# A change to a kernel

A Trainium2 kernel in raw Bass. Each change is traced through the code before it is run; then its result is given, and at the end why.

## The inputs

From the reference program:

~~~python
kernel_name = 'mk_gnn_preln_d1_gnn_r8_25a263'
_drawn_inputs = setup_inputs
def setup_inputs(seed: int=0):
    np.random.seed(seed)
    _w = jnp.asarray
    def _rec_inputs():
        import jax
        import jax.numpy as jnp
        _gk = jax.random.key(seed)
        x = -0.0001006 + 1 * jax.random.normal(jax.random.fold_in(_gk, 1), (6250, 96), jnp.float32)
        _s = jax.random.randint(jax.random.fold_in(_gk, 2), (100000,), 0, 6250, jnp.int32)
        _d = jax.random.randint(jax.random.fold_in(_gk, 3), (100000,), 0, 6250, jnp.int32)
        _loop = jnp.arange(6250, dtype=jnp.int32)
        src = jnp.concatenate([_s, _d, _loop])
        dst = jnp.concatenate([_d, _s, _loop])
        _o = jnp.argsort(dst, stable=True)
        src = src[_o]
        dst = dst[_o]
        edge_attr_96 = -4.21973e-05 + 0.999841 * jax.random.normal(jax.random.fold_in(_gk, 12), (206250, 96), jnp.float32)
        return (x, src, dst, edge_attr_96)
    x, src, dst, edge_attr_96 = _rec_inputs()
    def _L0_gnn_setup():
        import jax, jax.numpy as jnp
        import numpy as np
        N_NODES = 6250
        N_EDGES = 100000
        EMB = 96
        HID = 2 * EMB
        key = jax.random.key(seed)
        ks = jax.random.split(key, 8)
        h = jax.random.normal(ks[0], (N_NODES, EMB), dtype=jnp.float32)
        edge_attr = jax.random.normal(ks[1], (N_EDGES, EMB), dtype=jnp.float32)
        src = jax.random.randint(ks[2], (N_EDGES,), 0, N_NODES, dtype=jnp.int32)
        dst = jax.random.randint(ks[3], (N_EDGES,), 0, N_NODES, dtype=jnp.int32)
        W1 = jax.random.normal(ks[4], (EMB, HID), dtype=jnp.float32) * (1.0 / np.sqrt(EMB))
        b1 = jnp.zeros((HID,), dtype=jnp.float32)
        W2 = jax.random.normal(ks[5], (HID, EMB), dtype=jnp.float32) * (1.0 / np.sqrt(HID))
        b2 = jnp.zeros((EMB,), dtype=jnp.float32)
        eps = jnp.zeros((1,), dtype=jnp.float32)
        return {'h': h, 'edge_attr': edge_attr, 'src': src, 'dst': dst, 'W1': W1, 'b1': b1, 'W2': W2, 'b2': b2, 'eps': eps}
    _L0_gnn_all = _L0_gnn_setup()
    _L0_gnn_in = {k: v for k, v in _L0_gnn_all.items() if k in ('W1', 'b1', 'W2', 'b2', 'eps')}
    del _L0_gnn_all
    return {'x': x, 'src': src, 'dst': dst, 'edge_attr_96': edge_attr_96, 'L0_gnn_W1': _L0_gnn_in['W1'], 'L0_gnn_b1': _L0_gnn_in['b1'], 'L0_gnn_W2': _L0_gnn_in['W2'], 'L0_gnn_b2': _L0_gnn_in['b2'], 'L0_gnn_eps': _L0_gnn_in['eps']}
def setup_inputs(seed=0):
    import zlib
    import numpy as np
    out = dict(_drawn_inputs(seed))
    spreads = {'L0_gnn_b1': (0.0, 0.8), 'L0_gnn_b2': (0.0, 0.8)}
    factors = {}
    for name, (base, spread) in spreads.items():
        noise = np.random.default_rng([zlib.crc32(name.encode()), seed]).standard_normal(out[name].shape)
        drawn = base * np.exp(spread * noise) if base else spread * noise
        out[name] = jnp.asarray(drawn.astype(out[name].dtype))
    for name, factor in factors.items():
        out[name] = (out[name] * factor).astype(out[name].dtype)
    return out
~~~

## The kernel

This version passes the check below. Parts that the changes do not touch are left out, as marked.

~~~python
from contextlib import ExitStack
import concourse.bass as bass
from concourse import mybir
F32 = mybir.dt.float32
I32 = mybir.dt.int32
F16 = mybir.dt.float16
ALU = mybir.AluOpType
ACT = mybir.ActivationFunctionType
AX_X = mybir.AxisListType.X
P = 128
STEP = 32
TILE_NODES = 2
TPB = P // TILE_NODES
CHUNK = 16
CHUNKS = TPB // CHUNK
OCT = 8
OCTS = TPB // OCT
GROUP = 32
GROUPS = P // GROUP
GT = 10
TURN = 3
OBS = 4
WINS = 3
WINDOW = P // STEP
# ... lines 25 to 35 stand in the diff
def build(nc, x, src, dst, edge, w1, b1, w2, b2, eps, out):
    N, C = x.shape
    E = src.shape[0]
    H = w1.shape[1] // C
    NT = -(-N // P)
    NM = NT - GATHERED
    NLAST = N - (NT - 1) * P
    ZW = NT * TILE_NODES
    SAMPLES = -(-E // STEP)
    PAIRS = -(-NT // 2)
    MPAIRS = -(-NM // 2)
    GE = P * GT
    ELAST = E - GE
# ... lines 49 to 55 stand in the diff
    DREST = E - DP * DW
    assert 0 < DREST < DW and DW % STEP == 0 and P * DK >= SAMPLES + WINDOW
    LASTROW = SAMPLES
# ... lines 59 to 65 stand in the diff
        def pb(name, shape, dt=F32):
            return ctx.enter_context(nc.psum_tensor(name, shape, dt))
        def sem(name):
            return ctx.enter_context(nc.semaphore(name))
        keys_dram = nc.dram_tensor("packed_keys", [P * DK, STEP * 2], I32).ap()
        h_dram = nc.dram_tensor("h_rows", [NT * P, C], F32).ap()
        x_sb = sb("x_sb", [P, NT, C])
# ... lines 73 to 75 left out
        edge_home = sb("edges", [P, TURN, GROUPS, GT, C])
        edges = [edge_home[:, k, :, :, :] for k in range(TURN)]
        dst_sb = [sb(f"dst{k}", [P, GROUPS, GT], I32) for k in range(TURN)]
        gather_home = sb("gathered_edges", [P, 2, GROUPS, GT, C])
        gathered = [gather_home[:, k, :, :, :] for k in range(2)]
        gather_dst = [sb(f"gather_dst{k}", [P, GROUPS, GT], I32) for k in range(2)]
        gather_src = [sb(f"gather_src{k}", [P, GROUPS, GT], I32) for k in range(2)]
        z_home = sb("z", [P, CHUNKS, CHUNK, ZW], F16)
        lo_home = sb("lo_hot", [P, CHUNKS, CHUNK, P], F16)
        z = [z_home[:, k, :, :] for k in range(CHUNKS)]
        lo_hot = [lo_home[:, k, :, :] for k in range(CHUNKS)]
        hot = [sb(f"hot{k}", [P, GROUPS * GT, GROUP]) for k in range(3)]
        rel = [sb(f"rel{k}", [P, GROUPS, GT]) for k in range(3)]
# ... lines 89 to 93 left out
        scratch = [gathered[k].rearrange("p g t c -> p (g t c)").bitcast(I32) for k in range(2)]
        D = scratch[0][:, 0:DW + 1]
        S = scratch[1][:, 0:DW]
        steps = scratch[1][0:DP + 1, 0:DW]
        S_lo = scratch[1][:, DW:2 * DW]
        early = hot[2][:, :, :].rearrange("p t w -> p (t w)")
        bn = early[:, 0:6 * NT].rearrange("p (t s) -> p t s", s=6)
        picked = early[:, 6 * NT:6 * NT + 2 * GCOLS].rearrange("p (a q k) -> p a q k", a=2, k=2 * GROUPS)
# ... lines 102 to 130 left out
        xat = sb("xat", [P, GROUPS])
        xthr = sb("xthr", [P, GROUPS])
        xmask = sb("xmask", [P, GROUPS, GT])
        place_i = sb("place_i", [P, GT], I32)
        place = sb("place", [P, GT])
# ... lines 136 to 138 left out
        z_marks_i = sb("z_marks_i", [P, ZW], I32)
        z_marks = sb("z_marks", [P, ZW], F16)
        diff_i = sb("diff_i", [P, P], I32)
        ident = sb("ident", [P, P])
# ... lines 143 to 148 left out
        w1_sb = sb("w1_sb", [C, H, C])
        w2_sb = sb("w2_sb", [C, H, C])
        b1_sb = sb("b1_sb", [C, H])
        b2_sb = sb("b2_sb", [P, C])
        eps_sb = sb("eps_sb", [P, 1])
        agg = sb("agg", [P, 2 * C])
        aggT = sb("aggT", [C, P])
        hid = sb("hid", [C, H, P])
        ob = [sb(f"ob{k}", [P, C]) for k in range(OBS)]
        gather_agg = sb("gather_agg", [P, C])
        gather_aggT = sb("gather_aggT", [C, P])
        gather_hid = sb("gather_hid", [C, H, P])
        gather_ob = sb("gather_ob", [P, C])
# ... lines 162 to 164 left out
        agg_ps = [pb(f"agg_ps{k}", [P, 512]) for k in range(2)]
        mlp_ps = pb("mlp_ps", [P, 512])
        key_ps = pb("key_ps", [P, 512])
# ... lines 168 to 189 left out
        keep_ready = sem("keep_ready")
# ... lines 191 to 211 left out
        key_read = sem("key_read")
        z_ready = sem("z_ready")
        oct_done = sem("oct_done")
        oct_read = sem("oct_read")
# ... lines 216 to 219 left out
        edges_done = sem("edges_done")
        agg_done = sem("agg_done")
        sums_ready = sem("sums_ready")
        aggT_done = sem("aggT_done")
        aggT_ready = sem("aggT_ready")
        hid_done = sem("hid_done")
        hid_ready = sem("hid_ready")
        out_done = sem("out_done")
        out_ready = sem("out_ready")
# ... lines 229 to 231 left out
        gather_done = [sem(f"gather_done{k}") for k in range(2)]
        gather_rel = sem("gather_rel")
        gather_hot = sem("gather_hot")
        gather_summed = sem("gather_summed")
        gather_agg_read = sem("gather_agg_read")
        gather_aggT_done = sem("gather_aggT_done")
        gather_aggT_ready = sem("gather_aggT_ready")
        gather_hid_done = sem("gather_hid_done")
        gather_hid_ready = sem("gather_hid_ready")
        gather_out_done = sem("gather_out_done")
        gather_out_ready = sem("gather_out_ready")
# ... lines 243 to 260 left out
        g_aggT = sem("g_aggT_ready")
        g_hid_done = sem("g_hid_done")
        g_hid = sem("g_hid_ready")
        g_out_done = sem("g_out_done")
        g_out_ready = sem("g_out_ready")
        g_stored = sem("g_out_stored")
        ROWS = [slice(0, HALF), slice(HALF, NT)]
        def all_stored(engine):
            for k in range(OBS):
                engine.wait_ge(out_stored[k], 16 * len(range(k, NM, OBS)))
# ... lines 271 to 276 stand in the diff
        @block.sync
        def _(sp):
            sp.wait_ge(d_clear, 1)
            sp.dma_start(D[0:DP, :], bass.AP(dst.tensor, 0, [[DW, DP], [1, DW + 1]])).then_inc(d_in, 16)
            sp.dma_start(D[DP:DP + 1, 0:DREST], dst[DP * DW:E].rearrange("(o k) -> o k", o=1)).then_inc(d_in, 16)
# ... lines 282 to 284 left out
            sp.dma_start(x_sb[:, 0:HALF, :], x[0:HALF * P, :].rearrange("(t p) c -> p t c", p=P)).then_inc(x_in[0], 16)
            sp.dma_start(x_sb[:, HALF:NT - 1, :], x[HALF * P:(NT - 1) * P, :].rearrange("(t p) c -> p t c", p=P)).then_inc(x_in[1], 16)
            sp.wait_ge(x_clear, 1)
            sp.dma_start(x_sb[0:NLAST, NT - 1, :], x[(NT - 1) * P:N, :]).then_inc(x_in[1], 16)
# ... lines 289 to 291 left out
            with nc.allow_non_contiguous_dma(reason="bias of 192 values to columns"):
                sp.dma_start(b1_sb[:, :], b1.rearrange("(j c) -> c j", c=C)).then_inc(w_in, 16)
            sp.dma_start(w1_sb[:, :, :], w1.rearrange("k (j c) -> k j c", c=C)).then_inc(w_in, 16)
            sp.dma_start(w2_sb[:, :, :], w2.rearrange("(j k) c -> k j c", k=C)).then_inc(w_in, 16)
            sp.dma_start(b2_sb[:, :], b2.partition_broadcast(P)).then_inc(w_in, 16)
            sp.dma_start(eps_sb[:, :], eps.partition_broadcast(P)).then_inc(w_in, 16)
            def load(b):
                k = b % TURN
                for g in range(GROUPS):
                    e0 = sp.value_load(e_tab[0:1, b * GROUPS + g:b * GROUPS + g + 1], min_val=0, max_val=ELAST)
                    sp.dma_start(dst_sb[k][:, g, :], dst[bass.ds(e0, GE)].rearrange("(p t) -> p t", t=GT)).then_inc(ids_in[k], 16)
                    sp.dma_start(edge_rows(b)[:, g, :, :], edge[bass.ds(e0, GE), :].rearrange("(p t) c -> p t c", t=GT)).then_inc(edges_in[k], 16)
            def load_gathered(j):
                k = j % 2
                for g in range(GROUPS):
                    at = (NM + j) * GROUPS + g
                    e0 = sp.value_load(e_tab[0:1, at:at + 1], min_val=0, max_val=ELAST)
                    sp.dma_start(gather_src[k][:, g, :], src[bass.ds(e0, GE)].rearrange("(p t) -> p t", t=GT)).then_inc(gather_in[k], 16)
                    sp.dma_start(gathered[k][:, g, :, :], edge[bass.ds(e0, GE), :].rearrange("(p t) c -> p t c", t=GT)).then_inc(gather_in[k], 16)
                    sp.dma_start(gather_dst[k][:, g, :], dst[bass.ds(e0, GE)].rearrange("(p t) -> p t", t=GT)).then_inc(gather_ids_in[k], 16)
            def store(b):
                rows = min(P, N - b * P)
                sp.wait_ge(out_ready, b + 1)
                sp.dma_start(out[b * P:b * P + rows, :], ob[b % OBS][0:rows, :]).then_inc(out_stored[b % OBS], 16)
            def store_gathered(j):
                b = NM + j
                rows = min(P, N - b * P)
                sp.wait_ge(gather_out_ready, j + 1)
                sp.dma_start(out[b * P:b * P + rows, :], gather_ob[0:rows, :]).then_inc(gather_stored, 16)
# ... lines 321 to 333 left out
            for b in range(TURN, NM):
                sp.wait_ge(edges_done, b - TURN + 1)
# ... lines 336 to 338 left out
                if attached(b - TURN - 1) is not None and attached(b - TURN - 1) + 2 < GATHERED:
                    j = attached(b - TURN - 1)
                    sp.wait_ge(gather_summed, j + 1)
# ... lines 342 to 344 left out
                if attached(b - STORE_LAG) is not None:
                    store_gathered(attached(b - STORE_LAG))
            for b in range(NM - STORE_LAG, NM + 1):
                if attached(b) is not None and b >= NM - 1:
                    store_gathered(attached(b))
# ... lines 350 to 357 left out
            at = sp.alloc_register("edge_row")
# ... lines 359 to 365 left out
            def general_block(b, rows):
                with sp.Fori(0, passes) as r:
                    n = sp.snap(total_passes, min_val=0, max_val=NT * MAXR)
                    reached(g_edges_done, n)
                    for g in range(GROUPS):
# ... lines 371 to 374 left out
                        sp.dma_start(dst_sb[0][:, g, :], dst[bass.ds(e1, GE)].rearrange("(p t) -> p t", t=GT)).then_inc(g_ids_in, 16)
                        sp.dma_start(edges[0][:, g, :, :], edge[bass.ds(e1, GE), :].rearrange("(p t) c -> p t c", t=GT)).then_inc(g_edges_in, 16)
# ... lines 377 to 385 left out
        def _(pool):
            nc.gpsimd.iota(iota_i[:, :], [[1, P]], base=0, channel_multiplier=0).then_inc(iotas, 1)
            nc.gpsimd.iota(diff_i[:, :], [[1, P]], base=0, channel_multiplier=-1).then_inc(iotas, 1)
            nc.gpsimd.iota(z_marks_i[:, :], [[1, NT], [SPREAD, TILE_NODES]], base=0, channel_multiplier=0).then_inc(iotas, 1)
            nc.gpsimd.iota(base_i[:, :], [[SPREAD * TILE_NODES * P, PAIRS]], base=0, channel_multiplier=SPREAD * TILE_NODES).then_inc(iotas, 1)
            nc.gpsimd.iota(gbase_i[:, :], [[GROUP, GCOLS]], base=0, channel_multiplier=0).then_inc(iotas, 1)
            nc.gpsimd.iota(place_i[:, :], [[1, GT]], base=0, channel_multiplier=GT).then_inc(iotas, 1)
# ... lines 393 to 412 left out
            nc.gpsimd.tensor_scalar(eps_sb[:, :], eps_sb[:, :], 1.0, None, ALU.add).then_inc(eps_ready, 1)
            for k in range(2):
                pool.wait_ge(h_ready, k + 1)
                nc.gpsimd.tensor_tensor(x_sb[:, ROWS[k], :], x_sb[:, ROWS[k], :],
                                        b2_sb[:, :].rearrange("p (o c) -> p o c", o=1).broadcast_to([P, ROWS[k].stop - ROWS[k].start, C]),
                                        ALU.add).then_inc(bias_added, 1)
            fetched = WINS
            pool.wait_ge(h_stored, 32)
            for j in range(GATHERED):
                k = j % 2
                pool.wait_ge(gather_in[k], (j // 2 + 1) * (2 * 16 * GROUPS))
                for g in range(GROUPS):
                    for t in range(GT):
# ... lines 426 to 428 left out
                        nc.gpsimd.indirect_dma_start(
                            out=gathered[k][:, g, t, :], out_offset=None, in_=h_dram,
                            in_offset=bass.IndirectOffsetOnAxis(ap=gather_src[k][:, g, t:t + 1], axis=0),
                            compute_op=ALU.add).then_inc(gather_done[k], 16)
# ... lines 433 to 444 left out
            def general_block(b):
# ... lines 446 to 448 left out
                with pool.Fori(0, passes) as r:
# ... lines 450 to 452 left out
                    nc.gpsimd.tensor_scalar(xrow[:, :], xrow[:, :], 4.0, float(LASTROW), ALU.add, ALU.min).then_inc(g_row, 1)
# ... lines 454 to 459 left out
                    nc.gpsimd.tensor_scalar(keyT[0][:, :], win[0][:, :, 0], base[:, q:q + 1], 1.0 / SPREAD, ALU.subtract, ALU.mult).then_inc(g_keys, 1)
# ... lines 461 to 466 left out
        def _(v):
# ... lines 468 to 474 left out
            nc.vector.memset(x_sb[:, NT - 1, :], 0.0).then_inc(x_clear, 1)
# ... lines 476 to 489 left out
            def moments(t0, t1):
                for t in range(t0, t1):
                    last = nc.vector.bn_stats(bn[:, t, :], x_sb[:, t, :])
                return last
            def variance(k):
# ... lines 495 to 502 left out
                nc.vector.tensor_scalar(spread, spread, 1.0 / C, 1e-5, ALU.mult, ALU.add).then_inc(var_ready, 1)
# ... lines 504 to 526 left out
            nc.vector.tensor_copy(hist[:, :], key_ps[:, 0:PAIRS]).then_inc(hist_ready, 1)
            nc.vector.scalar_tensor_tensor(packed[:, :, 0], D[:, 0:DW], float(SPREAD), packed[:, :, 0], ALU.mult, ALU.add).then_inc(words_ready, 1)
            v.wait_ge(total_done, 1)
            nc.vector.tensor_copy(total, key_ps[0:PAIRS, P:2 * P]).then_inc(total_ready, 1)
# ... lines 531 to 550 left out
            nc.vector.tensor_copy(reach_row[:, :], key_ps[0:1, 2 * P:3 * P]).then_inc(spread_read, 1)
            normal(0)
            def pick(q):
# ... lines 554 to 556 left out
                nc.vector.tensor_scalar(keyT[q % 2][:, :], win[q % WINS][:, :, 0], base[:, q:q + 1], 1.0 / SPREAD, ALU.subtract, ALU.mult).then_inc(keys_ready, 1)
# ... lines 558 to 562 left out
            def passes_needed():
# ... lines 564 to 571 left out
                chain(nc.vector.tensor_scalar(need_i[:, 1:2], need[:, 1:2], float(GT * P // STEP) - 31.0, 31.0, ALU.subtract, ALU.max))
                nc.vector.tensor_scalar(need_i[:, 0:1], need_i[:, 0:1], 2, None, ALU.logical_shift_right)
                chain(nc.vector.tensor_scalar(need_i[:, 1:2], need_i[:, 1:2], 5, None, ALU.logical_shift_right))
                nc.vector.tensor_scalar(need[:, 3:4], keep[0:1, 0:1], -float(MAXR - 1), float(MAXR), ALU.mult, ALU.add)
                chain(nc.vector.tensor_copy(need[:, 0:2], need_i[:, 0:2]))
                chain(nc.vector.tensor_scalar(need[:, 0:1], need[:, 0:1], 1.0, 1.0, ALU.add, ALU.max))
# ... lines 578 to 580 left out
            def residual(k):
                v.wait_ge(eps_ready, 1)
                v.wait_ge(bias_added, k + 1)
                nc.vector.scalar_tensor_tensor(x_sb[:, ROWS[k], :], h_sb[:, ROWS[k], :], eps_sb[:, 0:1], x_sb[:, ROWS[k], :],
                                               ALU.mult, ALU.add).then_inc(res_ready, 1)
# ... lines 586 to 589 left out
            def keep_sorted():
                v.wait_ge(falls_done, 1)
                nc.vector.tensor_scalar(keep[:, :], mlp_ps[:, 2 * PAIRS:2 * PAIRS + 1], 0.0, None, ALU.is_equal).then_inc(keep_ready, 1)
            def relative(ids, at, buf, done, value):
                nc.vector.tensor_tensor(rel[buf][:, :, :], ids[:, :, :],
                                        gbase[:, at].rearrange("p (g o) -> p g o", o=1).broadcast_to([P, GROUPS, GT]),
                                        ALU.subtract).then_inc(done, 1)
                v.wait_ge(done, value)
            def compare(buf):
                return nc.vector.tensor_tensor(
                    hot[buf][:, :, :],
                    iota_w[:, :].rearrange("p (o w) -> p o w", o=1).broadcast_to([P, GROUPS * GT, GROUP]),
                    rel[buf][:, :, :].rearrange("p g (t o) -> p (g t) o", o=1).broadcast_to([P, GROUPS * GT, GROUP]), ALU.is_equal)
            def edge_hots(b):
                v.wait_ge(ids_in[b % TURN], (b // TURN + 1) * (16 * GROUPS))
                if b >= 2:
                    v.wait_ge(edges_done, b - 1)
                relative(dst_sb[b % TURN], slice(b * GROUPS, (b + 1) * GROUPS), b % 2, rel_ready, b + 1)
                compare(b % 2).then_inc(hot_ready, 1)
            def chunk(b, c):
                at = TPB * (b % 2) + CHUNK * c
                if b >= 1:
                    v.wait_ge(oct_done, b * OCTS + (2 * c + 2 - OCTS))
                one_hots(z[c], key2[b // 2 % 2][:, 0, at:at + CHUNK, :], z_marks, CHUNK, ZW)
                one_hots(lo_hot[c], key2[b // 2 % 2][:, 1, at:at + CHUNK, :], iota_z, CHUNK, P).then_inc(z_ready, 1)
            def finish(b):
                v.wait_ge(out_done, b + 1)
                if b >= OBS:
                    v.wait_ge(out_stored[b % OBS], 16 * (b // OBS))
                nc.vector.tensor_tensor(ob[b % OBS][:, :], x_sb[:, b, :], mlp_ps[:, OUT_AT:OUT_AT + C], ALU.add).then_inc(out_ready, 1)
            def gathered_hots(j):
                v.wait_ge(gather_ids_in[j % 2], (j // 2 + 1) * (16 * GROUPS))
                if j >= 1:
                    v.wait_ge(gather_summed, j)
                relative(gather_dst[j % 2], slice((NM + j) * GROUPS, (NM + j + 1) * GROUPS), 2, gather_rel, j + 1)
                compare(2).then_inc(gather_hot, 1)
            def finish_gathered(j):
# ... lines 627 to 633 stand in the diff
                    low_part(0)
                    residual(0)
                    low_part(1)
                    residual(1)
                v.wait_ge(key_read, b // 2 + 1)
                edge_hots(b)
# ... lines 640 to 667 stand in the diff
            v.reg_mov(total_passes, 0)
            value = v.alloc_register("vector_wait_value")
            def reached(signal, count):
                v.reg_mov(value, count)
                v.wait_ge(need_ready, 1)
                v.wait_ge(signal, value)
            REL_OPS = 4
            def general_block(b):
                groups = bass.ds(b * GROUPS, GROUPS)
                reached(g_edges_done, v.snap(total_passes, min_val=0, max_val=NT * MAXR))
                nc.vector.tensor_scalar(xat[:, :], e_raw[:, groups], float(ELAST + GE), None, ALU.subtract)
                with v.Fori(0, passes):
                    n = v.snap(total_passes, min_val=0, max_val=NT * MAXR)
                    reached(g_edges_done, n)
                    reached(g_ids_in, (n + 1) * (16 * GROUPS))
                    relative(dst_sb[0], groups, 0, g_rel, n * REL_OPS + 1)
                    nc.vector.tensor_scalar(xat[:, :], xat[:, :], float(GE), None, ALU.add).then_inc(g_rel, 1)
                    v.wait_ge(g_rel, n * REL_OPS + 2)
                    nc.vector.tensor_tensor(xmask[:, :, :],
                                            place[:, :].rearrange("p (o t) -> p o t", o=1).broadcast_to([P, GROUPS, GT]),
                                            xat[:, :].rearrange("p (g o) -> p g o", o=1).broadcast_to([P, GROUPS, GT]),
                                            ALU.is_lt).then_inc(g_rel, 1)
                    v.wait_ge(g_rel, n * REL_OPS + 3)
                    nc.vector.scalar_tensor_tensor(rel[0][:, :, :], xmask[:, :, :], 1e6, rel[0][:, :, :],
                                                   ALU.mult, ALU.add).then_inc(g_rel, 1)
# ... lines 693 to 695 left out
                    v.wait_ge(g_oct_done, n * OCTS)
                    for c in range(CHUNKS):
                        one_hots(z[c], key2[0][:, 0, CHUNK * c:CHUNK * (c + 1), :], z_marks, CHUNK, ZW)
# ... lines 699 to 701 left out
                reached(g_out_done, b + 1)
                nc.vector.tensor_tensor(ob[0][:, :], x_sb[:, bass.ds(b, 1), :].rearrange("p o c -> p (o c)"),
                                        mlp_ps[:, OUT_AT:OUT_AT + C], ALU.add).then_inc(g_out_ready, 1)
# ... lines 705 to 709 left out
        def _(act):
            def copy_keys(out, first, tiles):
                return nc.scalar.activation(
                    out[:, :, 0:tiles, :],
                    key_ps[:, 0:2 * P].rearrange("p (a t o) -> p a t o", a=2, o=1)[:, :, first:first + tiles, :].broadcast_to([P, 2, tiles, 2]),
                    ACT.Copy)
            def next_keys(q):
                act.wait_ge(turned, q + 1)
                if q >= 2:
                    act.wait_ge(z_ready, (2 * q - 2) * CHUNKS)
                copy_keys(key2[q % 2], 0, 2 * TPB).then_inc(key_read, 1)
            def read_octet(k, o):
                return nc.scalar.activation(
                    adj[k][:, :, 2 * OCT * o:2 * OCT * (o + 1)].rearrange("p h (t q) -> p t h q", q=2),
                    oct_ps[:, o % 2, :].rearrange("p (t w) -> p t w", w=P)[:, :, 0:ZW].rearrange("p t (h q) -> p t h q", q=2),
                    ACT.Copy, scale=1.0 / SCALE)
            def take_sums(k):
# ... lines 727 to 737 stand in the diff
            for k in range(2):
                act.wait_ge(var_ready, k + 1)
                nc.scalar.activation(rstd[:, ROWS[k]], stat[:, 2, ROWS[k]], ACT.Sqrt).then_inc(std_ready, 1)
                act.wait_ge(norm_ready, k + 1)
                for t in range(ROWS[k].start, ROWS[k].stop):
                    if t == KEYS_AFTER:
                        next_keys(0)
                    last = nc.scalar.activation(h_sb[:, t, :], x_sb[:, t, :], ACT.Relu, bias=shift[:, t:t + 1], scale=rstd[:, t:t + 1])
                last.then_inc(h_ready, 1)
# ... lines 747 to 780 stand in the diff
            act.reg_mov(total_passes, 0)
            def general_block(b, half):
                with act.Fori(0, passes):
                    n = act.snap(total_passes, min_val=0, max_val=NT * MAXR)
                    act.wait_ge(g_turned, n + 1)
                    act.wait_ge(g_z, n * CHUNKS)
                    copy_keys(key2[0], TPB * half, TPB).then_inc(g_key_read, 1)
                    act.wait_ge(g_slots_done, n)
                    for o in range(OCTS):
                        act.wait_ge(g_oct_done, n * OCTS + (o + 1))
                        read_octet(0, o).then_inc(g_oct_read, 1)
                    act.reg_add(total_passes, total_passes, 1)
# ... lines 793 to 801 stand in the diff
                    general_block(q * 2, 0)
                    general_block(q * 2 + 1, 1)
                general_block(NT - 1, 0)
        @block.tensor
        def _(pe):
            pe.wait_ge(consts, 1)
            pe.wait_ge(sample_hot, 1)
            for k in range(DK):
                last = nc.tensor.matmul(key_ps[:, 0:PAIRS], slo[:, k, :], shi[:, k, 0:PAIRS], start=(k == 0), stop=(k == DK - 1))
            last.then_inc(hist_done, 1)
            pe.wait_ge(hist_ready, 1)
            nc.tensor.matmul(key_ps[0:PAIRS, P:2 * P], hist[:, :], ones[:, :], start=True, stop=True).then_inc(total_done, 1)
            pe.wait_ge(total_ready, 1)
            for a, tri in ((0, below), (1, upto)):
                nc.tensor.matmul(mlp_ps[:, PAIRS * a:PAIRS * (a + 1)], tri, hist[:, :], start=True, stop=False)
                last = nc.tensor.matmul(mlp_ps[:, PAIRS * a:PAIRS * (a + 1)], total, below[0:PAIRS, 0:PAIRS], start=False, stop=True)
            last.then_inc(cnt_done, 1)
# ... lines 819 to 821 left out
            nc.tensor.transpose(key_ps[0:1, 2 * P:3 * P], reach1[:, :], ident[:, :]).then_inc(spread_done, 1)
            def turn_keys(k, w):
                nc.tensor.transpose(key_ps[:, 0:P], keyT[k][:, :], ident[:, :])
                return nc.tensor.transpose(key_ps[:, P:2 * P], win[w][:, :, 1].bitcast(F32), ident[:, :])
            def octet(o):
                for t in range(OCT):
                    at = OCT * (o % 2) + t
                    last = nc.tensor.matmul(oct_ps[:, o % 2, P * t:P * t + ZW], lo_hot[o // 2][:, at, :], z[o // 2][:, at, :], start=True, stop=True)
                return last
            def sum_edges(rows, hots, sums, fresh):
                for t in range(GT):
                    for g in range(GROUPS):
                        last = nc.tensor.matmul(sums[GROUP * g:GROUP * (g + 1), :], hots[:, g * GT + t, :], rows[:, g, t, :],
                                                start=fresh and t == 0, stop=False, skip_group_check=True)
                return last
            def sum_slots(buf, h0, h1):
                for h in range(h0, h1):
                    last = nc.tensor.matmul(agg_ps[buf][:, 0:2 * C], adj[buf][:, h, :], hl[:, h, :], start=False, stop=(h == NT - 1),
# ... lines 840 to 856 stand in the diff
                if q >= 1:
                    pe.wait_ge(key_read, q)
                turn_keys(q % 2, q % WINS).then_inc(turned, 1)
# ... lines 860 to 917 stand in the diff
                            pe.wait_ge(oct_read, b * OCTS)
                            if behind is not None:
                                pe.wait_ge(gather_agg_read, behind + 1)
                        last = sum_slots((b - 1) % 2, SLOT_CUTS[o], SLOT_CUTS[o + 1])
                        if SLOT_CUTS[o + 1] == NT:
                            last.then_inc(agg_done, 1)
# ... lines 924 to 929 stand in the diff
            total_passes = pe.alloc_register("tensor_passes")
            pe.reg_mov(total_passes, 0)
            def general_block(b):
                pe.wait_ge(g_sums, b)
                nc.tensor.matmul(agg_ps[0][:, 0:2 * C], zeros[:, :], hl[:, 0, :], start=True, stop=False, skip_group_check=True)
                with pe.Fori(0, passes):
# ... lines 936 to 939 left out
                    pe.wait_ge(g_edges_in, (n + 1) * (16 * GROUPS))
                    pe.wait_ge(g_hot, n + 1)
                    sum_edges(edges[0], hot[0], agg_ps[0][:, 0:C], False).then_inc(g_edges_done, 1)
                    for o in range(OCTS):
                        if o % 2 == 0:
                            pe.wait_ge(g_z, n * CHUNKS + (o // 2 + 1))
                        pe.wait_ge(g_oct_read, n * OCTS + o)
                        octet(o).then_inc(g_oct_done, 1)
                    pe.wait_ge(g_oct_read, (n + 1) * OCTS)
                    sum_slots(0, 0, NT).then_inc(g_slots_done, 1)
                    pe.reg_add(total_passes, total_passes, 1)
# ... lines 951 to 959 stand in the diff
                    general_block(b)
_INS = ["x", "src", "dst", "edge_attr_96", "L0_gnn_W1", "L0_gnn_b1", "L0_gnn_W2", "L0_gnn_b2", "L0_gnn_eps"]
def kernel(**inputs):
    import numpy as np
# ... lines 964 to 975 left out
~~~

## The check

Each version is built for the chip and then run in the instruction-level simulator with its race detector on. The run must end, and the outputs must be finite and agree with the reference within bounds. A version can fail by a data race, a semaphore race, a deadlock, NaN or inf, wrong values, a read of memory that it has not written, or a refusal by the build. The simulator fills memory that was never written with NaN and refuses most reads of bytes that still belong to an earlier tile.

## Change 1, to the kernel above

~~~diff
--- before.py
+++ after.py
@@ -25,11 +25,13 @@
 SPREAD = 64
 SCALE = 4096.0
 EDGES_AFTER = 2
+RELU_AFTER = 4
 SLOTS_AFTER = (10, 2, 0, 6, 10, 8, 0, 13)
 SLOTS_FIRST = 0
-GATHERED = 5
-ATTACHED = (10, 18, 26, 36, 44)
-FETCH_EVERY = 9
+GATHERED = 4
+ATTACHED = (14, 24, 34, 42)
+TAIL_CUTS = (8, 18, 34)
+FETCH_EVERY = 7
 FETCH_FIRST = 5
 STORE_LAG = 7
 KEYS_AFTER = 16
@@ -49,7 +51,7 @@
     GCOLS = PAIRS * 2 * GROUPS
     SLOT_CUTS = [sum(SLOTS_AFTER[:o]) for o in range(OCTS + 1)]
     assert SLOT_CUTS[OCTS] == NT
-    assert ZW % 2 == 0 and NT <= SPREAD and len(ATTACHED) == GATHERED and not any(a % 2 for a in ATTACHED) and ATTACHED[-1] <= NM
+    assert ZW % 2 == 0 and NT <= SPREAD and len(ATTACHED) == GATHERED and not any(a % 2 for a in ATTACHED) and ATTACHED[-1] <= NM - 3
     DP = 126
     DW = 1632
     DK = DW // STEP
@@ -59,7 +61,9 @@
     MAXR = -(-SAMPLES // 4) + 1
     HALF = 24
     FAR = 32767
-    OUT_AT = 3 * P
+    OUT_AT = P
+    GATHERED_OUT_AT = 2 * P
+    TURN_AT = 2 * P
     with ExitStack() as ctx:
         def sb(name, shape, dt=F32):
             return ctx.enter_context(nc.sbuf_tensor(name, shape, dt))
@@ -271,6 +275,8 @@
             engine.wait_ge(gather_stored, 16 * GATHERED)
         def attached(b):
             return ATTACHED.index(b) if b in ATTACHED else None
+        def gathered_buffer(j):
+            return j % 2
         def edge_rows(b):
             return gathered[1] if b == 1 else edges[b % TURN]
         block = ctx.enter_context(nc.Block())
@@ -627,7 +633,7 @@
                 v.wait_ge(gather_out_done, j + 1)
                 if j >= 1:
                     v.wait_ge(gather_stored, 16 * j)
-                nc.vector.tensor_tensor(gather_ob[:, :], x_sb[:, NM + j, :], key_ps[:, OUT_AT:OUT_AT + C], ALU.add).then_inc(gather_out_ready, 1)
+                nc.vector.tensor_tensor(gather_ob[:, :], x_sb[:, NM + j, :], mlp_ps[:, GATHERED_OUT_AT:GATHERED_OUT_AT + C], ALU.add).then_inc(gather_out_ready, 1)
             for b in range(NM):
                 if b == 1:
                     count_falls()
@@ -640,28 +646,23 @@
                 if attached(b) is not None:
                     gathered_hots(attached(b))
                 chunk(b, 0)
-                if attached(b - 2) is not None:
-                    finish_gathered(attached(b - 2))
                 if b == 1:
                     keep_sorted()
                 if b % 2 == 0 and b // 2 + 1 < MPAIRS:
                     pick(b // 2 + 1)
-                for c in range(1, CHUNKS):
+                chunk(b, 1)
+                if b >= 4:
+                    finish(b - 4)
+                if attached(b - 3) is not None:
+                    finish_gathered(attached(b - 3))
+                for c in range(2, CHUNKS):
                     chunk(b, c)
-                if b >= 3:
-                    finish(b - 3)
-            if attached(NM) is not None:
-                gathered_hots(attached(NM))
             passes_needed()
-            finish(NM - 3)
-            for b in range(NM - 2, NM + 1):
-                if attached(b) is not None and b < NM:
-                    finish_gathered(attached(b))
-                if b < NM - 1:
-                    finish(b)
-            if attached(NM) is not None:
-                finish_gathered(attached(NM))
-            finish(NM - 1)
+            finish(NM - 4)
+            if attached(NM - 3) is not None:
+                finish_gathered(attached(NM - 3))
+            for b in range(NM - 3, NM):
+                finish(b)
             v.wait_ge(need_ready, 1)
             passes = v.value_load(need_i[0:1, 3:4], min_val=1, max_val=MAXR)
             total_passes = v.alloc_register("vector_passes")
@@ -727,11 +728,11 @@
                 return nc.scalar.activation(agg[:, :], agg_ps[k][:, 0:2 * C], ACT.Copy)
             def take_gathered_sums(k):
                 return nc.scalar.activation(gather_agg[:, :], agg_ps[k][:, 2 * C:3 * C], ACT.Copy)
-            def take_turned(to, bank):
-                return nc.scalar.activation(to[:, :], bank[0:C, 0:P], ACT.Copy)
-            def relu(to, bank):
+            def take_turned(to, at):
+                return nc.scalar.activation(to[:, :], key_ps[0:C, at:at + P], ACT.Copy)
+            def relu(to, at):
                 for j in range(H):
-                    last = nc.scalar.activation(to[:, j, :], bank[0:C, P * (1 + j):P * (2 + j)], ACT.Relu, bias=b1_sb[:, j:j + 1])
+                    last = nc.scalar.activation(to[0:C, j, :], key_ps[0:C, at + P * j:at + P * (j + 1)], ACT.Relu, bias=b1_sb[:, j:j + 1])
                 return last
             act.wait_ge(split_ready, 1)
             nc.scalar.activation(packed[:, :, 1].bitcast(F32), S_lo, ACT.Copy).then_inc(lows_ready, 1)
@@ -747,34 +748,49 @@
                 act.wait_ge(h_ready, k + 1)
                 nc.scalar.activation(hl[:, ROWS[k], 0:C], h_sb[:, ROWS[k], :], ACT.Copy, scale=SCALE).then_inc(high_ready, 1)
             act.wait_ge(w_in, 16 * 5)
-            for b in range(NM + 2):
+            def next_sums(n):
+                act.wait_ge(agg_done, n + 1)
+                if n >= 1:
+                    act.wait_ge(aggT_done, n)
+                take_sums(n % 2).then_inc(sums_ready, 1)
+            def next_turned(n):
+                act.wait_ge(aggT_done, n + 1)
+                take_turned(aggT, TURN_AT).then_inc(aggT_ready, 1)
+            def next_relu(n):
+                act.wait_ge(hid_done, n + 1)
+                if n >= 1:
+                    act.wait_ge(out_done, n)
+                relu(hid, TURN_AT).then_inc(hid_ready, 1)
+            for b in range(NM):
                 here, behind = attached(b), attached(b - 1)
+                if b >= 2:
+                    next_sums(b - 2)
                 for o in range(OCTS):
-                    if o == 0 and b >= 2:
-                        act.wait_ge(agg_done, b - 1)
-                        if b >= 3:
-                            act.wait_ge(aggT_done, b - 2)
-                        take_sums(b % 2).then_inc(sums_ready, 1)
-                    if b < NM:
-                        act.wait_ge(oct_done, b * OCTS + (o + 1))
-                        read_octet(b % 2, o).then_inc(oct_read, 1)
-                    if o == 1 and behind is not None:
-                        act.wait_ge(gather_hid_done, behind + 1)
-                        relu(gather_hid, key_ps).then_inc(gather_hid_ready, 1)
-                    if o == 2 and b >= 2:
-                        act.wait_ge(aggT_done, b - 1)
-                        take_turned(aggT, mlp_ps).then_inc(aggT_ready, 1)
-                    if o == 3 and b % 2 == 0 and b // 2 + 1 < MPAIRS:
-                        next_keys(b // 2 + 1)
-                    if o == 4 and b >= 2:
-                        act.wait_ge(hid_done, b - 1)
-                        relu(hid, mlp_ps).then_inc(hid_ready, 1)
-                    if o == 4 and here is not None:
-                        act.wait_ge(gather_summed, here + 1)
-                        take_gathered_sums(b % 2).then_inc(gather_agg_read, 1)
-                    if o == 6 and here is not None:
-                        act.wait_ge(gather_aggT_done, here + 1)
-                        take_turned(gather_aggT, key_ps).then_inc(gather_aggT_ready, 1)
+                    act.wait_ge(oct_done, b * OCTS + (o + 1))
+                    read_octet(b % 2, o).then_inc(oct_read, 1)
+                    if o == EDGES_AFTER:
+                        if b >= 2:
+                            act.wait_ge(aggT_done, b - 1)
+                        if b % 2 == 0 and b // 2 + 1 < MPAIRS:
+                            next_keys(b // 2 + 1)
+                        if behind is not None:
+                            act.wait_ge(gather_aggT_done, behind + 1)
+                            take_turned(gather_aggT, 0).then_inc(gather_aggT_ready, 1)
+                        if b >= 2:
+                            next_turned(b - 2)
+                    if o == RELU_AFTER:
+                        if b >= 2:
+                            next_relu(b - 2)
+                        if behind is not None:
+                            act.wait_ge(gather_hid_done, behind + 1)
+                            relu(gather_hid, 0).then_inc(gather_hid_ready, 1)
+                        if here is not None:
+                            act.wait_ge(gather_summed, here + 1)
+                            take_gathered_sums(b % 2).then_inc(gather_agg_read, 1)
+            for n in range(NM - 2, NM):
+                next_sums(n)
+                next_turned(n)
+                next_relu(n)
             act.wait_ge(need_ready, 1)
             passes = act.value_load(need_i[0:1, 3:4], min_val=1, max_val=MAXR)
             total_passes = act.alloc_register("scalar_passes")
@@ -793,9 +809,9 @@
                 act.wait_ge(g_slots_done, act.snap(total_passes, min_val=0, max_val=NT * MAXR))
                 take_sums(0).then_inc(g_sums, 1)
                 act.wait_ge(g_aggT_done, b + 1)
-                take_turned(aggT, mlp_ps).then_inc(g_aggT, 1)
+                take_turned(aggT, TURN_AT).then_inc(g_aggT, 1)
                 act.wait_ge(g_hid_done, b + 1)
-                relu(hid, mlp_ps).then_inc(g_hid, 1)
+                relu(hid, TURN_AT).then_inc(g_hid, 1)
             with act.If(passes > 1):
                 all_stored(act)
                 with act.Fori(0, PAIRS - 1) as q:
@@ -840,17 +856,17 @@
                                             skip_group_check=True)
                 return last
             def turn_both():
-                nc.tensor.matmul(mlp_ps[0:C, 0:P], agg[:, 0:C], ident[:, :], start=True, stop=False)
-                return nc.tensor.matmul(mlp_ps[0:C, 0:P], agg[:, C:2 * C], ident[:, :], start=False, stop=True)
-            def turn_sums(sums, bank):
-                return nc.tensor.transpose(bank[0:C, 0:P], sums[:, :], ident[:, :])
-            def hidden(turned_sums, bank):
+                nc.tensor.matmul(key_ps[0:C, TURN_AT:TURN_AT + P], agg[:, 0:C], ident[:, :], start=True, stop=False)
+                return nc.tensor.matmul(key_ps[0:C, TURN_AT:TURN_AT + P], agg[:, C:2 * C], ident[:, :], start=False, stop=True)
+            def turn_gathered():
+                return nc.tensor.transpose(key_ps[0:C, 0:P], gather_agg[:, :], ident[:, :])
+            def hidden(turned_sums, at):
                 for j in range(H):
-                    last = nc.tensor.matmul(bank[0:C, P * (1 + j):P * (2 + j)], w1_sb[:, j, :], turned_sums[:, :], start=True, stop=True)
+                    last = nc.tensor.matmul(key_ps[0:C, at + P * j:at + P * (j + 1)], w1_sb[:, j, :], turned_sums[:, :], start=True, stop=True)
                 return last
-            def project(hidden_values, bank):
+            def project(hidden_values, at):
                 for j in range(H):
-                    last = nc.tensor.matmul(bank[:, OUT_AT:OUT_AT + C], hidden_values[:, j, :], w2_sb[:, j, :], start=(j == 0), stop=(j == H - 1))
+                    last = nc.tensor.matmul(mlp_ps[:, at:at + C], hidden_values[:, j, :], w2_sb[:, j, :], start=(j == 0), stop=(j == H - 1))
                 return last
             def next_keys(q):
                 pe.wait_ge(keys_ready, q + 1)
@@ -860,58 +876,69 @@
             pe.wait_ge(spread_read, 1)
             next_keys(0)
             pe.wait_ge(w_in, 16 * 5)
-            for b in range(NM + 2):
+            def next_turn(n):
+                pe.wait_ge(sums_ready, n + 1)
+                if n >= 1:
+                    pe.wait_ge(hid_ready, n)
+                turn_both().then_inc(aggT_done, 1)
+            def next_hidden(n):
+                pe.wait_ge(aggT_ready, n + 1)
+                hidden(aggT, TURN_AT).then_inc(hid_done, 1)
+            def output_free(n):
+                if n >= 1:
+                    pe.wait_ge(out_ready, n)
+                else:
+                    pe.wait_ge(keep_ready, 1)
+            def next_project(n):
+                pe.wait_ge(hid_ready, n + 1)
+                output_free(n)
+                if attached(n) is not None:
+                    pe.wait_ge(gather_out_ready, attached(n) + 1)
+                project(hid, OUT_AT).then_inc(out_done, 1)
+            for b in range(NM):
                 here, behind = attached(b), attached(b - 1)
                 for o in range(OCTS):
-                    if b < NM:
-                        if o % 2 == 0:
-                            pe.wait_ge(z_ready, b * CHUNKS + (o // 2 + 1))
-                        if b >= 1 or o >= 2:
-                            pe.wait_ge(oct_read, b * OCTS + (o - 1))
-                        octet(o).then_inc(oct_done, 1)
-                    if o == 1 and b >= 2:
-                        pe.wait_ge(sums_ready, b - 1)
+                    if o % 2 == 0:
+                        pe.wait_ge(z_ready, b * CHUNKS + (o // 2 + 1))
+                    if b >= 1 or o >= 2:
+                        pe.wait_ge(oct_read, b * OCTS + (o - 1))
+                    octet(o).then_inc(oct_done, 1)
+                    if o == EDGES_AFTER:
                         if b >= 3:
-                            pe.wait_ge(out_ready, b - 2)
-                        else:
-                            pe.wait_ge(keep_ready, 1)
-                        turn_both().then_inc(aggT_done, 1)
-                    if o == 2 and b % 2 == 0 and b // 2 + 1 < MPAIRS:
+                            pe.wait_ge(hid_ready, b - 2)
                         if attached(b - 2) is not None:
-                            pe.wait_ge(gather_out_ready, attached(b - 2) + 1)
-                        next_keys(b // 2 + 1)
-                    if o == EDGES_AFTER and b < NM:
+                            pe.wait_ge(gather_hid_ready, attached(b - 2) + 1)
+                        if b % 2 == 0 and b // 2 + 1 < MPAIRS:
+                            next_keys(b // 2 + 1)
+                        if behind is not None:
+                            pe.wait_ge(gather_agg_read, behind + 1)
+                            turn_gathered().then_inc(gather_aggT_done, 1)
+                        if b >= 2:
+                            next_turn(b - 2)
                         pe.wait_ge(hot_ready, b + 1)
                         pe.wait_ge(edges_in[b % TURN], (b // TURN + 1) * (16 * GROUPS))
+                        sum_edges(edge_rows(b), hot[b % 2], agg_ps[b % 2][:, 0:C], True).then_inc(edges_done, 1)
+                        if here is not None:
+                            k = gathered_buffer(here)
+                            pe.wait_ge(gather_hot, here + 1)
+                            pe.wait_ge(gather_done[k], (here // 2 + 1) * (16 * GROUPS * GT))
+                            if here >= 1:
+                                pe.wait_ge(gather_agg_read, here)
+                            sum_edges(gathered[k], hot[2], agg_ps[b % 2][:, 2 * C:3 * C], False).then_inc(gather_summed, 1)
+                        if b % 2 == 0 and b // 2 + 1 < MPAIRS:
+                            pe.wait_ge(key_read, b // 2 + 2)
+                        if behind is not None:
+                            pe.wait_ge(aggT_ready, b - 1)
+                            pe.wait_ge(gather_aggT_ready, behind + 1)
+                            hidden(gather_aggT, 0).then_inc(gather_hid_done, 1)
                         if b >= 2:
-                            pe.wait_ge(sums_ready, b - 1)
-                        sum_edges(edge_rows(b), hot[b % 2], agg_ps[b % 2][:, 0:C], True).then_inc(edges_done, 1)
-                    if o == EDGES_AFTER and here is not None:
-                        pe.wait_ge(gather_hot, here + 1)
-                        pe.wait_ge(gather_done[here % 2], (here // 2 + 1) * (16 * GROUPS * GT))
-                        if here >= 1:
-                            pe.wait_ge(gather_agg_read, here)
-                        if b == NM:
-                            pe.wait_ge(sums_ready, b - 1)
-                        sum_edges(gathered[here % 2], hot[2], agg_ps[b % 2][:, 2 * C:3 * C], b == NM).then_inc(gather_summed, 1)
-                    if o == 3 and b >= 2:
-                        pe.wait_ge(aggT_ready, b - 1)
-                        hidden(aggT, mlp_ps).then_inc(hid_done, 1)
-                    if o == 3 and behind is not None:
-                        pe.wait_ge(gather_hid_ready, behind + 1)
-                        project(gather_hid, key_ps).then_inc(gather_out_done, 1)
-                    if o == 5 and here is not None:
-                        pe.wait_ge(gather_agg_read, here + 1)
-                        if b // 2 + 1 < MPAIRS:
-                            pe.wait_ge(key_read, b // 2 + 2)
-                        turn_sums(gather_agg, key_ps).then_inc(gather_aggT_done, 1)
-                    if o == 6 and b >= 2:
-                        pe.wait_ge(hid_ready, b - 1)
-                        project(hid, mlp_ps).then_inc(out_done, 1)
-                    if o == 7 and here is not None:
-                        pe.wait_ge(gather_aggT_ready, here + 1)
-                        hidden(gather_aggT, key_ps).then_inc(gather_hid_done, 1)
-                    if 1 <= b <= NM and SLOTS_AFTER[o]:
+                            next_hidden(b - 2)
+                        if attached(b - 2) is not None:
+                            output_free(b - 3)
+                            project(gather_hid, GATHERED_OUT_AT).then_inc(gather_out_done, 1)
+                        if b >= 3:
+                            next_project(b - 3)
+                    if b >= 1 and SLOTS_AFTER[o]:
                         if o == SLOTS_FIRST:
                             if b == 1:
                                 pe.wait_ge(hl_ready, 2)
@@ -924,6 +951,18 @@
                 if b == 0:
                     pe.wait_ge(falls_ready, 1)
                     nc.tensor.matmul(mlp_ps[:, 2 * PAIRS:2 * PAIRS + 1], ones[0:DP + 1, :], falls[:, :], start=True, stop=True).then_inc(falls_done, 1)
+            pe.wait_ge(oct_read, NM * OCTS)
+            sum_slots((NM - 1) % 2, 0, TAIL_CUTS[0])
+            next_turn(NM - 2)
+            sum_slots((NM - 1) % 2, TAIL_CUTS[0], TAIL_CUTS[1])
+            next_hidden(NM - 2)
+            next_project(NM - 3)
+            sum_slots((NM - 1) % 2, TAIL_CUTS[1], TAIL_CUTS[2])
+            next_project(NM - 2)
+            sum_slots((NM - 1) % 2, TAIL_CUTS[2], NT).then_inc(agg_done, 1)
+            next_turn(NM - 1)
+            next_hidden(NM - 1)
+            next_project(NM - 1)
             pe.wait_ge(need_ready, 1)
             pe.wait_ge(g_start, 1)
             passes = pe.value_load(need_i[0:1, 3:4], min_val=1, max_val=MAXR)
@@ -951,9 +990,9 @@
                 pe.wait_ge(g_sums, b + 1)
                 turn_both().then_inc(g_aggT_done, 1)
                 pe.wait_ge(g_aggT, b + 1)
-                hidden(aggT, mlp_ps).then_inc(g_hid_done, 1)
+                hidden(aggT, TURN_AT).then_inc(g_hid_done, 1)
                 pe.wait_ge(g_hid, b + 1)
-                project(hid, mlp_ps).then_inc(g_out_done, 1)
+                project(hid, OUT_AT).then_inc(g_out_done, 1)
             with pe.If(passes > 1):
                 all_stored(pe)
                 with pe.Fori(0, NT) as b:
~~~

### Trace

1. The hunks, in order.
- Constants: `RELU_AFTER = 4`, `GATHERED = 4`, `ATTACHED = (14, 24, 34, 42)`, `TAIL_CUTS`, `FETCH_EVERY = 7`.
- Assert: `ATTACHED[-1] <= NM - 3`.
- `OUT_AT = P`, `GATHERED_OUT_AT = 2 * P`, `TURN_AT = 2 * P`.
- `gathered_buffer(j)` returns `j % 2`.
- `finish_gathered` reads `mlp_ps[:, 256:352]` instead of `key_ps`.
- Vector loop: `finish(b - 4)` and `finish_gathered(attached(b - 3))` after `chunk(b, 1)`; new tail.
- `take_turned`, `relu` read `key_ps` at an offset.
- Scalar loop runs to NM, with `next_sums`, `next_turned`, `next_relu`; new tail.
- General scalar path uses `TURN_AT`.
- `turn_both`, `turn_gathered`, `hidden` write `key_ps`; `project` writes `mlp_ps`.
- Tensor loop regrouped at `o == EDGES_AFTER`.
- Tensor tail; general tensor path.

2. Numbers. NT = 49, NM = 45, MPAIRS = 23, TPB = 64, CHUNKS = 4, OCTS = 8, H = 2. The assert holds: 42 <= 42, all entries even, four entries. `key_ps` is 512 fp32, one bank. Key transposes use columns 0:256, `turn_both` 256:384, `hidden(aggT, TURN_AT)` 256:512, gathered turn 0:128, gathered hidden 0:256. Everything fits, but the main and gathered paths and the keys now share one bank. The Trainium skill, "PSUM — Partial Sum Buffer", states that two engines on one bank and quadrant at once collide even on disjoint columns, so each ordering below is judged per bank.

3. `key_ps`, even block without attachment, b = 4, at o = 2.
PE waits `hid_ready >= 2` (both ReLU reads of n = 1 done, the scalar queue being strict FIFO), writes the keys for q = 3 (`turned` = 4), then `next_turn(2)` (`aggT_done` = 3).
ACT waits `aggT_done >= b - 1` = 3 before `next_keys(3)` and `next_turned(2)`. Could the key copy overlap `turn_both`? That wait closes it, since matmuls complete in program order.
PE then waits `key_read >= b // 2 + 2` = 4 and `aggT_ready >= 3` before `hidden`. ACT's `relu` waits `hid_done >= 3`. The next PE write, at b = 5, waits `hid_ready >= 3`. The chain is unbroken.

4. First blocks. b = 0: PE `next_keys(1)` waits `key_read >= 1`, ACT `next_keys(1)` waits `turned >= 2`; no other user. b = 2: PE `next_keys(2)` waits `key_read >= 2`, then `next_turn(0)` needs `sums_ready >= 1`, which ACT gives at the top of b = 2 after `agg_done >= 1` from b = 1, o = 7. ACT's `z_ready >= (2q - 2) * 4` = 8 for q = 2 is met by the chunks of blocks 0 and 1, so no stall arises there.

5. Gathered path, attachment j = 0 at b = 14.
b = 14: `sum_edges(gathered[0], ...)` into `agg_ps[0]` columns 192:288 follows the main `sum_edges`, whose `start` clears the bank's bits; `next_turn(12)` has waited `sums_ready >= 13`, so the old sums are read. ACT takes it at o = 4 after `gather_summed >= 1`. `sum_slots` into `agg_ps[0]` at b = 15 waits `gather_agg_read >= behind + 1`.
b = 15 (odd, no keys): PE waits `hid_ready >= 13` and `gather_agg_read >= 1`, writes `turn_gathered`, then `turn_both`. Columns 0:128 held keys read at b = 14 under `key_read >= 9`. ACT waits `aggT_done >= 14`, reads both turns. PE waits `aggT_ready >= 14` and `gather_aggT_ready >= 1`, writes the gathered hidden, then the main hidden. ACT waits `hid_done >= 14`, which follows both, then runs both ReLUs.
b = 16: PE waits `hid_ready >= 14` and `gather_hid_ready >= 1` before the keys overwrite 0:256. Ordered throughout.
`gather_hid` for j = 1 is rewritten at b = 25 after `gather_hid_done >= 2`, later in PE order than the projection at b = 16.

6. `mlp_ps`. Main output 128:224, gathered 256:352, one bank. b = 16: `output_free(13)` waits `out_ready >= 13`, so `finish(12)` has read; the gathered projection and `next_project(13)` follow (`out_done` = 14). Vector at b = 17 runs `finish(13)` (waits `out_done >= 14`), then `finish_gathered(0)`. The second group's `start` clears bits only; the first group is already complete. b = 17: `next_project(14)` waits `out_ready >= 14` and `gather_out_ready >= 1`. First use: `next_project(0)` at b = 3 waits `keep_ready >= 1`, covering the read of column 50. No overlap remains.

7. Does `finish(b - 4)` after `chunk(b, 1)` lock with PE? PE's `next_project(b - 3)` at (b, o = 2) needs `out_ready >= b - 3`, i.e. `finish(b - 4)`. Vector reaches it after `chunk(b, 1)`, which waits `oct_done >= 8b - 4`, met in block b - 1. `finish(b - 4)` needs `out_done >= b - 3` from (b - 1, o = 2). `chunk(b, 2)` comes later and waits only `8b - 2`. `pick(q)` for b = 2q - 2 precedes all this. No cycle on these counters.

8. Store waits. `finish(n)` waits `out_stored >= 16 * (n // 4)`: store n - 4. With `STORE_LAG = 7`, SP iteration b waits `edges_done >= b - 2`, loads, then stores b - 7, which needs `finish(b - 7)` in vector block b - 3. That needs store b - 11, from iteration b - 4. `edges_done >= b - 2` comes from block b - 3 before the projection wait. The ids for block b load at most one iteration after a store that vector block b - 4 frees. `store_gathered(0)` in iteration 21 needs vector block 17, whose loads came in iteration 17. The `store(...)` calls, SP's tail and the `FETCH_EVERY` lines are left out.

9. SP tail for j = 3. b = 42: in-loop `attached(b - 7)` reaches at most 37; the tail loop over 38..45 stores only for `b >= NM - 1` = 44, and 42 fails that. In the passing code, NM = 44: the loop reaches 36, and 44 >= 43 is stored in the tail. Is `store_gathered(3)` issued? By the printed lines, b = 42 meets `attached(b) is not None` but not `b >= 44`. Lines 350 to 357 are left out; line 350 follows directly inside or after that loop. In the passing code no attachment lay in 37..42, so no further case was needed there. Correcting for the start of the range: `range(NM - STORE_LAG, NM + 1)` begins at 37 there, and line 350 may hold `store(b)` and further cases, which cannot be confirmed.

10. Consequence if unissued: `gather_stored` stops at 48, rows 6144..6249 of `out` are never written, and `all_stored` waits for 64. The printed callers of `all_stored` sit under `If(passes > 1)`; any final wait on SP is left out. The printed lines show no store for j = 3.

11. Tails, briefly. PE `next_project(42)` waits `out_ready >= 42` and `gather_out_ready >= 4`; vector runs `finish(41)`, `finish_gathered(3)` after the b = 44 projections. `next_turn(43)` waits `hid_ready >= 43`. ACT reads `agg_ps[1]` while PE sums into `agg_ps[0]`. `next_sums(44)` waits `agg_done >= 45`, given by the last tail cut. Counts match.

12. Weighing. Every changed bank access closes on a named wait; the riskiest is the key copy beside `turn_both`, closed by `act.wait_ge(aggT_done, b - 1)`. The open point is the last gathered store: the printed `b >= NM - 1` excludes 42, which would give a hang on `gather_stored` or unwritten output. The loop's range covering 38..45 leaves room for a second, unprinted case directly after, so the fault is not established. On the printed lines alone the store is missing, and a wait for 64 that never ends is the likelier first sign.

Verdict before the run: it deadlocks (chance of passing: 46 in 100).

### Result

The version passed the check. It also gave the right result on a Trainium2 chip.

## Why change 1 passed

A near version failed with a data race:

~~~text
PsumBankConflict: PSUM bank conflict (core 0): Activation READ(key_ps) and the earlier PE WRITE(key_ps) both use PSUM bank 7, partitions 0-31, and nothing orders them: the earlier instruction is PE instruction #361 and engine Activation is only synchronized with PE instructions through #359.
Prior Instruction I-10195 :  PE Matmult out=[dt.float32@key_ps_set+256:[[512, 96], [1, 128]]] in=[dt.float32@ident_set:[[128, 128], [1, 128]], dt.float32@agg_set+96:[[192, 128], [1, 96]]] start_tensor_calc=False stop_tensor_calc=True tile_size=(128, 128) tile_position=(0, 0)  update:S[aggT_done]++1
[cut]
~~~

From that version to this one:

~~~diff
--- before.py
+++ after.py
@@ -770,4 +770,6 @@
                     read_octet(b % 2, o).then_inc(oct_read, 1)
                     if o == EDGES_AFTER:
+                        if b >= 2:
+                            act.wait_ge(aggT_done, b - 1)
                         if b % 2 == 0 and b // 2 + 1 < MPAIRS:
                             next_keys(b // 2 + 1)
~~~

The change moves the main turn and hidden products into `key_ps`, the bank that already holds the transposed keys. On even blocks TensorE issues `next_keys(b // 2 + 1)` into columns 0:256, then `next_turn(b - 2)`, whose `turn_both` writes columns 256:384. ScalarE's key copy waits for `turned`, which says nothing about the later `turn_both`. The deciding rule comes from the Trainium skill, "PSUM — Partial Sum Buffer": two engines on one bank and quadrant at once collide, even on disjoint columns.

The line that keeps it right is `act.wait_ge(aggT_done, b - 1)` ahead of `next_keys`. At b = 2, `next_turn(0)` raises `aggT_done` to 1 on its second matmul, so the copy starts after both writes. TensorE then stays out of the bank until `key_read >= b // 2 + 2` and `aggT_ready`.

The near version lacks that wait. Its message names the writer: a matmul at `key_ps_set+256` reading `agg_set+96` and raising `aggT_done`, the second matmul of `turn_both`, PE #361. Activation was synchronized only through #359, likely the key transpose that raises `turned`; the reader is likely `copy_keys`. Before the change `turn_both` wrote `mlp_ps`, so the copy never met it.

The trace in hindsight. Steps 3 and 12 named the real risk and the wait that closes it. The forecast went wrong in steps 9, 10 and 12. Step 9 asked "Is `store_gathered(3)` issued?" and admitted that further cases "cannot be confirmed". Step 12 still concluded "On the printed lines alone the store is missing", which, as ground for a verdict, assumed that the unprinted lines in or after the tail loop do not issue that store. The printed code left the point open: `range(NM - STORE_LAG, NM + 1)` runs over 38 to 45, while `b >= NM - 1` serves only 44 and 45, so whatever the loop does for blocks 38 to 43 stands in the unprinted lines, and whether that includes the store for j = 3 could not be read. The change also tightened the assert to `ATTACHED[-1] <= NM - 3` and left the SP code unchanged. The passing version has no such fault: the outputs agreed, last rows included. Step 10 gave no printed wait that could hang outside `If(passes > 1)`, so a hang had no printed support.

To carry over. When a change moves matmul outputs into a PSUM bank that another engine already reads, check each read against every TensorE write to that bank issued near it, whatever the columns, and find the wait that covers the last of them. A fault that rests on a line missing from a partly printed loop is an open point, not a finding.
